# Start-up schedule of the gated FFN: warm-up matmuls, second row's sums of squares, and the first body's down products and results

A Trainium2 kernel in raw Bass, reviewed for correctness before it was run.

## The reference

~~~python
import numpy as np
import jax
import jax.numpy as jnp
def _softmax(x, axis=-1):
    return jax.nn.softmax(x, axis=axis)
def _gelu(x):
    return jax.nn.gelu(x, approximate=True)
def _silu(x):
    return jax.nn.silu(x)
def _sigmoid(x):
    return jax.nn.sigmoid(x)
def _layernorm(x, axis=-1, eps=1e-05):
    m = jnp.mean(x, axis=axis, keepdims=True)
    v = jnp.var(x, axis=axis, keepdims=True)
    return (x - m) / jnp.sqrt(v + eps)
def _scatter_add(tgt, idx, src, axis=0):
    return tgt.at[idx].add(src)
def _segment_sum(src, seg, n):
    return jax.ops.segment_sum(src, seg, n)
kernel_name = 'mk_cond_seq_d1_seqx_r4_5a38b0'
def setup_inputs(seed: int=0):
    np.random.seed(seed)
    _w = jnp.asarray
    def _rec_inputs():
        import jax
        import jax.numpy as jnp
        _rk = jax.random.key(seed)
        x = -0.0003929 + 0.9999 * jax.random.normal(jax.random.fold_in(_rk, 1), (16, 256, 256), jnp.float32)
        _lenS = 256 - jax.random.randint(jax.random.fold_in(_rk, 7), (16,), 0, max(1, 256 // 4) + 1, jnp.int32)
        _lenS2 = 256 - jax.random.randint(jax.random.fold_in(_rk, 8), (16,), 0, max(1, 256 // 4) + 1, jnp.int32)
        cond_256 = -0.0209273 + 1.04763 * jax.random.normal(jax.random.fold_in(_rk, 11), (16, 64), jnp.float32)
        return (x, cond_256)
    x, cond_256 = _rec_inputs()
    def _L0_cond_setup():
        import jax, jax.numpy as jnp
        import numpy as np
        EPS = 1e-06
        def act_quant(x):
            scale = 127.0 / jnp.clip(jnp.max(jnp.abs(x), axis=-1, keepdims=True), 1e-05, None)
            return jnp.clip(jnp.round(x * scale), -128.0, 127.0) / scale
        def weight_quant(w):
            scale = 1.0 / jnp.clip(jnp.mean(jnp.abs(w)), 1e-05, None)
            return jnp.clip(jnp.round(w * scale), -1.0, 1.0) / scale
        key = jax.random.key(seed)
        k0, k1, k2, k3, k4 = jax.random.split(key, 5)
        B, S, D, FF, C = (4, 1024, 256, 1024, 64)
        return {'x': jax.random.normal(k0, (B, S, D), jnp.float32), 'cond': jax.random.normal(k1, (B, C), jnp.float32), 'norm_w': jax.random.normal(k2, (D, C), jnp.float32) * 0.02, 'up_w': jax.random.normal(k3, (2 * FF, D), jnp.float32) * 0.02, 'down_w': jax.random.normal(k4, (D, FF), jnp.float32) * 0.02}
    _L0_cond_all = _L0_cond_setup()
    _L0_cond_in = {k: v for k, v in _L0_cond_all.items() if k in ('norm_w', 'up_w', 'down_w')}
    del _L0_cond_all
    return {'x': x, 'cond_256': cond_256, 'L0_cond_norm_w': _L0_cond_in['norm_w'], 'L0_cond_up_w': _L0_cond_in['up_w'], 'L0_cond_down_w': _L0_cond_in['down_w']}
def reference(x, cond_256, L0_cond_norm_w, L0_cond_up_w, L0_cond_down_w):
    import jax
    import jax.numpy as jnp
    def _L0_cond_ref(x, cond, norm_w, up_w, down_w):
        import jax, jax.numpy as jnp
        import numpy as np
        EPS = 1e-06
        def act_quant(x):
            scale = 127.0 / jnp.clip(jnp.max(jnp.abs(x), axis=-1, keepdims=True), 1e-05, None)
            return jnp.clip(jnp.round(x * scale), -128.0, 127.0) / scale
        def weight_quant(w):
            scale = 1.0 / jnp.clip(jnp.mean(jnp.abs(w)), 1e-05, None)
            return jnp.clip(jnp.round(w * scale), -1.0, 1.0) / scale
        scale = cond @ norm_w.T + 1.0
        ms = jnp.mean(x * x, axis=-1, keepdims=True)
        h = x * (scale[:, None, :] * jax.lax.rsqrt(ms + EPS))
        u = h @ up_w.T
        val, gate = jnp.split(u, 2, axis=-1)
        h = val * jax.nn.gelu(gate, approximate=False)
        hq = h + jax.lax.stop_gradient(act_quant(h) - h)
        wq = down_w + jax.lax.stop_gradient(weight_quant(down_w) - down_w)
        y = hq @ wq.T
        return y + x
    x = _L0_cond_ref(x, cond_256, L0_cond_norm_w, L0_cond_up_w, L0_cond_down_w)
    return x
_drawn_inputs = setup_inputs
def setup_inputs(seed=0):
    import zlib
    import numpy as np
    out = dict(_drawn_inputs(seed))
    spreads = {}
    factors = {'cond_256': 8.0, 'L0_cond_norm_w': 8.0}
    for name, (base, spread) in spreads.items():
        noise = np.random.default_rng([zlib.crc32(name.encode()), seed]).standard_normal(out[name].shape)
        drawn = base * np.exp(spread * noise) if base else spread * noise
        out[name] = jnp.asarray(drawn.astype(out[name].dtype))
    for name, factor in factors.items():
        out[name] = (out[name] * factor).astype(out[name].dtype)
    return out
~~~

## The kernel before

This version passed the check below.

~~~python
from contextlib import ExitStack
import concourse.bass as bass
from concourse import mybir
P = 128
F32 = mybir.dt.float32
F32R = mybir.dt.float32r
BF16 = mybir.dt.bfloat16
FP16 = mybir.dt.float16
I32 = mybir.dt.int32
ALU = mybir.AluOpType
ACT = mybir.ActivationFunctionType
AX = mybir.AxisListType
EPS = 1e-6
CLIP = 1e-5
QMAX = 127.0
ROUND = 1.5 * 2.0 ** 23
FP16_BIAS = 1536.0
ROUND_FP16 = ROUND + 0x6600
WARM_UP = 9
RSQRT_SEED = float(0x5F3759DF)
RSQRT_STEPS = 3
def gated_ffn(nc, x_rows, x_cols, cond_norm_t, up_t, down_t, out_rows):
    bodies, _, K, body_tokens = x_cols.shape
    batches, _, per_batch, D = x_rows.shape
    C = cond_norm_t.shape[0]
    UP_BLOCKS, BLOCK = up_t.shape[1], up_t.shape[3]
    HALVES = UP_BLOCKS // 2
    FF = HALVES * BLOCK
    FCH = FF // P
    TILES = body_tokens // P
    ROWS = TILES // per_batch
    TOK = per_batch * P
    assert K * P == D and FCH * P == FF and bodies * ROWS == batches
    with ExitStack() as ctx:
        def sb(name, shape, dt):
            return ctx.enter_context(nc.sbuf_tensor(name, shape, dt))
        def psum(name, shape, dt):
            return ctx.enter_context(nc.psum_tensor(name, shape, dt))
        def sem(name):
            return ctx.enter_context(nc.semaphore(name))
        x_sb = sb("x_sb", [P, batches, per_batch, D], F32)
        xt_sb = sb("xt_sb", [P, bodies, K, body_tokens], F32)
        up_sb = sb("up_sb", [P, UP_BLOCKS, K, BLOCK], F32)
        down_sb = sb("down_sb", [P, FCH, D], F32)
        cond_norm_sb = sb("cond_norm_sb", [C, batches + D], F32)
        cond_sb = cond_norm_sb[:, 0:batches]
        norm_sb = cond_norm_sb[:, batches:batches + D].rearrange("c (k p) -> c k p", k=K)
        up_hi = sb("up_hi", [P, UP_BLOCKS, K, BLOCK], F32R)
        up_lo = sb("up_lo", [P, UP_BLOCKS, K, BLOCK], F32R)
        xs_hi = sb("xs_hi", [P, ROWS, K, TOK], F32R)
        xs_lo = sb("xs_lo", [P, ROWS, K, TOK], F32R)
        down_round = sb("down_round", [P, FCH, D], F32)
        down_abs = sb("down_abs", [P, FCH, D], F32)
        down_q = sb("down_q", [P, FCH, D], BF16)
        h_q = sb("h_q", [P, 2, FCH, P], BF16)
        gelu = sb("gelu", [P, HALVES, BLOCK], F32)
        h = sb("h", [P, 2, FF + 2], F32)
        h_round = sb("h_round", [P, 2, FF], F32)
        h_int = sb("h_int", [P, 2, FF], BF16)
        scale_sb = sb("scale_sb", [P, K, batches], F32)
        ones = sb("ones", [P, P], F32)
        round_bias = sb("round_bias", [P, 1], F32)
        last_round_bias = sb("last_round_bias", [P, 1], F32)
        ident = sb("ident", [P, P], FP16)
        warm = sb("warm", [P, BLOCK], BF16)
        square = sb("square", [P, TILES, D], F32)
        sumsq = sb("sumsq", [P, TILES], F32)
        ms = sb("ms", [P, TILES], F32)
        rs = sb("rs", [P, TILES], F32)
        rs_quant = sb("rs_quant", [P, TILES], F32)
        rs_next = sb("rs_next", [P, TILES], F32)
        newton = sb("newton", [P, TILES], F32)
        absmax = sb("absmax", [P, 1], F32)
        rowmax = sb("rowmax", [P, 2], F32)
        inverse = sb("inverse", [P, 1], F32)
        quant = sb("quant", [P, 2], F32)
        dequant = sb("dequant", [P, 2], F32)
        down_sum = sb("down_sum", [P, 1], F32)
        down_mean = sb("down_mean", [P, 1], F32)
        down_scale = sb("down_scale", [P, 1], F32)
        down_factor = sb("down_factor", [P, 1], F32)
        LAST_PARTS = [slice(0, BLOCK // 2), slice(BLOCK // 2, BLOCK)]
        gate_ps = [psum(f"gate_ps{c}", [P, BLOCK], F32) for c in range(HALVES)]
        val_ps = [psum(f"val_ps{c}", [P, BLOCK], F32) for c in range(HALVES)]
        last_turn_ps = [ps[:, :].bitcast(FP16) for ps in gate_ps]
        setup_ps = psum("setup_ps", [P, 512], F32)
        last_val_ps = [val_ps[HALVES - 1], setup_ps]
        y_ps = [psum(f"y_ps{n}", [P, 512], F32) for n in range(2)]
        spare_ps = psum("spare_ps", [P, BLOCK], F32)
        first_ps = [[gate_ps[0], val_ps[0], gate_ps[1], val_ps[1]], [setup_ps, spare_ps, y_ps[0], y_ps[1]]]
        cond_loaded = sem("cond_loaded")
        up_loaded = [[sem(f"up_loaded{n}{k}") for k in range(K)] for n in range(UP_BLOCKS)]
        down_loaded = sem("down_loaded")
        xt_first_loaded = [sem(f"xt_first_loaded{k}") for k in range(K)]
        x_first_loaded = sem("x_first_loaded")
        xt_loaded = sem("xt_loaded")
        x_loaded = sem("x_loaded")
        stored = sem("stored")
        sp_passed = sem("sp_passed")
        pool_passed = sem("pool_passed")
        ones_ready = sem("ones_ready")
        bias_ready = sem("bias_ready")
        warm_ready = sem("warm_ready")
        ident_zero = sem("ident_zero")
        ident_ready = sem("ident_ready")
        scale_ps_ready = sem("scale_ps_ready")
        scale_ready = sem("scale_ready")
        up_hi_ready = sem("up_hi_ready")
        up_lo_ready = sem("up_lo_ready")
        down_sum_ready = sem("down_sum_ready")
        down_sum_ps_ready = sem("down_sum_ps_ready")
        down_step = sem("down_step")
        down_scale_ready = sem("down_scale_ready")
        down_round_ready = sem("down_round_ready")
        down_clip_ready = sem("down_clip_ready")
        down_q_ready = sem("down_q_ready")
        sumsq_ready = sem("sumsq_ready")
        ms_ready = sem("ms_ready")
        newton_step = sem("newton_step")
        rs_ready = sem("rs_ready")
        xs_hi_ready = sem("xs_hi_ready")
        xs_first_ready = sem("xs_first_ready")
        xs_ready = sem("xs_ready")
        gate_ready = sem("gate_ready")
        val_ready = sem("val_ready")
        gelu_ready = sem("gelu_ready")
        h_ready = sem("h_ready")
        absmax_ready = sem("absmax_ready")
        rowmax_ready = sem("rowmax_ready")
        inverse_ready = sem("inverse_ready")
        quant_ready = sem("quant_ready")
        dequant_ready = sem("dequant_ready")
        round_ready = sem("round_ready")
        h_int_ready = sem("h_int_ready")
        turned = [sem(f"turned{n}") for n in range(2)]
        y_ready = sem("y_ready")
        y_done = sem("y_done")
        last_val_ready = sem("last_val_ready")
        last_h_ready = sem("last_h_ready")
        last_rounded = [sem(f"last_rounded{c}") for c in range(HALVES)]
        last_turned = [sem(f"last_turned{c}") for c in range(HALVES)]
        last_h_q_ready = [sem(f"last_h_q_ready{c}") for c in range(HALVES)]
        block = ctx.enter_context(nc.Block())
        def wait_alone(engine, semaphore, value, passed):
            engine.wait_ge(semaphore, value)
            engine.sem_inc(passed, 1)
        def of_slot(i, j):
            return i * (TILES // 2) + j // 2
        def products(i, j, c, first):
            return c * 2 + j + 1 if first and j < 2 else (i * TILES + j) * HALVES + c + 1
        def before(i, j):
            return (i, j - 1) if j >= 1 else (i - 1, j - 1 + TILES)
        def two_before(i, j):
            return before(*before(i, j))
        @block.sync
        def _(sp):
            def load_body(i):
                sp.wait_ge(xt_loaded, 16 * i)
                sp.wait_ge(x_loaded, 16 * i)
                sp.dma_start(x_sb[:, bass.ds(i * ROWS, ROWS), :, :],
                             x_rows[bass.ds(i * ROWS, ROWS)].rearrange("b p j d -> p b j d"))\
                    .then_inc(x_loaded, 16)
                sp.dma_start(xt_sb[:, bass.ds(i, 1), :, :].rearrange("p o k t -> p (o k t)"),
                             x_cols[bass.ds(i, 1)].rearrange("o p k t -> p (o k t)"))\
                    .then_inc(xt_loaded, 16)
            def store_row(b):
                sp.wait_ge(y_done, (b + 1) * per_batch)
                sp.dma_start(out_rows[bass.ds(b, 1)].rearrange("o p j d -> (o p) (j d)"),
                             x_sb[:, bass.ds(b, 1), :, :].rearrange("p o j d -> p (o j d)")).then_inc(stored, 16)
            def turn(t, slot, reused):
                if reused:
                    wait_alone(sp, y_ready, t - 1, sp_passed)
                wait_alone(sp, h_int_ready, t + 1, sp_passed)
                sp.dma_start_transpose(h_q[:, slot, :, :], h_int[:, slot, :]).then_inc(turned[slot], 16)
            def body(i, first, load, last):
                for j in range(TILES):
                    if not (last and j == TILES - 1):
                        turn(i * TILES + j, j % 2, not (first and j < 2))
                    if j % per_batch == 1 and not (first and j == 1):
                        store_row(i * ROWS + j // per_batch - 1)
                    if load and j == 1:
                        load_body(i + 2)
            sp.dma_start(cond_norm_sb[:, :], cond_norm_t).then_inc(cond_loaded, 16)
            for n in range(UP_BLOCKS):
                for k in range(K):
                    if n == 0:
                        sp.dma_start(xt_sb[:, 0, k, 0:TOK], x_cols[0, :, k, 0:TOK]).then_inc(xt_first_loaded[k], 16)
                    sp.dma_start(up_sb[:, n, k, :], up_t[:, n, k, :]).then_inc(up_loaded[n][k], 16)
                if n == 0:
                    sp.dma_start(x_sb[:, 0, :, :], x_rows[0]).then_inc(x_first_loaded, 16)
            sp.dma_start(xt_sb[:, 0, :, TOK:body_tokens], x_cols[0, :, :, TOK:body_tokens]).then_inc(xt_loaded, 16)
            sp.dma_start(x_sb[:, 1, :, :], x_rows[1]).then_inc(x_loaded, 16)
            sp.dma_start(down_sb[:, :, :], down_t).then_inc(down_loaded, 16)
            load_body(1)
            body(0, True, True, False)
            with sp.Fori(1, bodies - 2) as i:
                body(i, False, True, False)
            body(bodies - 2, False, False, False)
            body(bodies - 1, False, False, True)
            for j in range(per_batch):
                sp.wait_ge(y_done, (batches - 1) * per_batch + j + 1)
                sp.dma_start(out_rows[batches - 1, :, j, :], x_sb[:, batches - 1, j, :]).then_inc(stored, 16)
            sp.wait_ge(stored, 16 * (batches - 1 + per_batch))
        @block.gpsimd
        def _(pool):
            def rsqrt(chain, tiles):
                v, y, w = ms[:, tiles], rs_next[:, tiles], newton[:, tiles]
                steps = 1 + 4 * RSQRT_STEPS
                nc.gpsimd.tensor_scalar(v, sumsq[:, tiles], 1.0 / D, EPS, ALU.mult, ALU.add).then_inc(ms_ready, 1)
                pool_wait(ms_ready, chain + 1)
                nc.gpsimd.tensor_scalar(y.bitcast(I32), v.bitcast(I32), -0.5, RSQRT_SEED, ALU.mult, ALU.add)\
                    .then_inc(newton_step, 1)
                for n in range(RSQRT_STEPS):
                    at = chain * steps + 4 * n
                    pool_wait(newton_step, at + 1)
                    nc.gpsimd.tensor_tensor(w, y, y, ALU.mult).then_inc(newton_step, 1)
                    pool_wait(newton_step, at + 2)
                    nc.gpsimd.tensor_tensor(w, w, v, ALU.mult).then_inc(newton_step, 1)
                    pool_wait(newton_step, at + 3)
                    nc.gpsimd.tensor_scalar(w, w, -0.5, 1.5, ALU.mult, ALU.add).then_inc(newton_step, 1)
                    pool_wait(newton_step, at + 4)
                    nc.gpsimd.tensor_tensor(y, w, y, ALU.mult).then_inc(newton_step, 1)
                pool_wait(newton_step, (chain + 1) * steps)
            def use_rs(tiles):
                nc.gpsimd.tensor_scalar(rs_quant[:, tiles], rs_next[:, tiles], QMAX, None, ALU.mult)\
                    .then_inc(rs_ready, 1)
                nc.gpsimd.tensor_copy(rs[:, tiles], rs_next[:, tiles]).then_inc(rs_ready, 1)
            def pool_wait(semaphore, value):
                wait_alone(pool, semaphore, value, pool_passed)
            nc.gpsimd.memset(round_bias[:, :], ROUND).then_inc(bias_ready, 1)
            nc.gpsimd.memset(last_round_bias[:, :], ROUND_FP16).then_inc(bias_ready, 1)
            nc.gpsimd.memset(warm[:, :], 0.0).then_inc(warm_ready, 1)
            nc.gpsimd.memset(ones[:, :], 1.0).then_inc(ones_ready, 1)
            nc.gpsimd.memset(ident[:, :], 0.0).then_inc(ident_zero, 1)
            pool.wait_ge(ident_zero, 1)
            nc.gpsimd.affine_select(out=ident[:, :], in_=ident[:, :], compare_op=ALU.not_equal, fill=1.0,
                                    base=0, pattern=[[-1, P]], channel_multiplier=1).then_inc(ident_ready, 1)
            early, late = slice(0, TILES // 2), slice(TILES // 2, TILES)
            pool.wait_ge(sumsq_ready, TILES // 2)
            rsqrt(0, early)
            use_rs(early)
            pool.wait_ge(sumsq_ready, TILES)
            rsqrt(1, late)
            use_rs(late)
            pool.wait_ge(down_loaded, 16)
            pool.wait_ge(down_scale_ready, 1)
            nc.gpsimd.tensor_scalar(down_round[:, :, :], down_sb[:, :, :], down_scale[:, :], ROUND,
                                    ALU.mult, ALU.add).then_inc(down_round_ready, 1)
            with pool.Fori(1, bodies) as i:
                pool_wait(sumsq_ready, (i + 1) * TILES)
                rsqrt(i + 1, slice(0, TILES))
                pool_wait(quant_ready, i * TILES - TILES // 2)
                use_rs(early)
                pool_wait(quant_ready, i * TILES)
                use_rs(late)
        @block.tensor
        def _(pe):
            def parts(b_slot, j):
                tokens = slice((j % per_batch) * P, (j % per_batch + 1) * P)
                for k in range(K):
                    yield k, xs_hi[:, b_slot, k, tokens], up_hi
                    yield k, xs_hi[:, b_slot, k, tokens], up_lo
                    yield k, xs_lo[:, b_slot, k, tokens], up_hi
            def first_products():
                for n in range(UP_BLOCKS):
                    for k in range(K):
                        if n == 0:
                            pe.wait_ge(xs_first_ready, k + 1)
                        pe.wait_ge(up_hi_ready, n * K + k + 1)
                        for j in range(2):
                            out, tokens = first_ps[j][n], slice(j * P, (j + 1) * P)
                            nc.tensor.matmul(out[:, :], xs_hi[:, 0, k, tokens], up_hi[:, n, k, :],
                                             start=(k == 0), stop=False)
                            nc.tensor.matmul(out[:, :], xs_lo[:, 0, k, tokens], up_hi[:, n, k, :],
                                             start=False, stop=False)
                        pe.wait_ge(up_lo_ready, n * K + k + 1)
                        for j in range(2):
                            out, tokens = first_ps[j][n], slice(j * P, (j + 1) * P)
                            mm = nc.tensor.matmul(out[:, :], xs_hi[:, 0, k, tokens], up_lo[:, n, k, :],
                                                  start=False, stop=(k == K - 1))
                            if k == K - 1:
                                mm.then_inc(val_ready if n % 2 else gate_ready, 1)
            def up_product(out, j, n, columns, done):
                every = list(parts(j // per_batch, j))
                for m, (k, x_part, up_part) in enumerate(every):
                    mm = nc.tensor.matmul(out[:, 0:columns.stop - columns.start], x_part, up_part[:, n, k, columns],
                                          start=(m == 0), stop=(m == len(every) - 1))
                mm.then_inc(done, 1)
            def gate_half(i, j, c, first):
                pe.wait_ge(gelu_ready, HALVES * (0 if first and j == 2 else i * TILES + j - 1) + c + 1)
                up_product(gate_ps[c], j, 2 * c, slice(0, BLOCK), gate_ready)
            def val_half(i, j, c, first):
                pe.wait_ge(h_ready, HALVES * (0 if first and j == 2 else i * TILES + j - 1) + c + 1)
                up_product(val_ps[c], j, 2 * c + 1, slice(0, BLOCK), val_ready)
            def last_val_half():
                c = HALVES - 1
                pe.wait_ge(h_ready, HALVES * (bodies * TILES - 1))
                for out, part in zip(last_val_ps, LAST_PARTS):
                    up_product(out, TILES - 1, 2 * c + 1, part, last_val_ready)
            def down_product(i, j, reused):
                t, slot = i * TILES + j, j % 2
                pe.wait_ge(turned[slot], 16 * (of_slot(i, j) + 1))
                if reused:
                    pe.wait_ge(y_done, t - 1)
                for n in range(FCH):
                    mm = nc.tensor.matmul(y_ps[slot][:, 0:D], h_q[:, slot, n, :], down_q[:, n, :],
                                          start=(n == 0), stop=(n == FCH - 1))
                mm.then_inc(y_ready, 1)
            def body(i, first, last):
                for j in range(2 if first else 0, TILES):
                    if j % per_batch == 0:
                        pe.wait_ge(xs_ready, i * ROWS + j // per_batch)
                    gate_half(i, j, 0, first)
                    if first and j == 2:
                        pe.wait_ge(ones_ready, 1)
                        pe.wait_ge(down_sum_ready, 1)
                        pe.wait_ge(gelu_ready, HALVES + 1)
                        nc.tensor.matmul(setup_ps[:, 0:1], ones[:, :], down_sum[:, :], start=True, stop=True)\
                            .then_inc(down_sum_ps_ready, 1)
                    val_half(i, j, 0, first)
                    gate_half(i, j, 1, first)
                    if not first:
                        down_product(*two_before(i, j), True)
                    if last and j == TILES - 1:
                        last_val_half()
                    else:
                        val_half(i, j, 1, first)
                    if first:
                        if j == 2:
                            pe.wait_ge(down_q_ready, 1)
                            pe.wait_ge(gelu_ready, 2 * HALVES)
                        else:
                            pe.wait_ge(h_ready, 2 * HALVES)
                        down_product(0, j - 2, False)
            pe.wait_ge(cond_loaded, 16)
            for k in range(K):
                mm = nc.tensor.matmul(setup_ps[:, k * batches:(k + 1) * batches], norm_sb[:, k, :], cond_sb,
                                      start=True, stop=True)
            mm.then_inc(scale_ps_ready, 1)
            pe.wait_ge(warm_ready, 1)
            for n in range(WARM_UP):
                nc.tensor.matmul(y_ps[0][:, :], warm[:, 0:P], warm[:, :], start=True, stop=True)
            pe.wait_ge(scale_ready, 1)
            first_products()
            body(0, True, False)
            with pe.Fori(1, bodies - 1) as i:
                body(i, False, False)
            body(bodies - 1, False, True)
            down_product(bodies - 1, TILES - 2, True)
            pe.wait_ge(ident_ready, 1)
            slot = (TILES - 1) % 2
            low = h_round[:, slot, :].bitcast(FP16).rearrange("p (f two) -> p f two", two=2)[:, :, 0]
            half = FCH // HALVES
            for c in (1, 0):
                pe.wait_ge(last_rounded[c], 1)
                for n in range(half):
                    f = c * half + n
                    mm = nc.tensor.transpose(last_turn_ps[c][:, n * P:(n + 1) * P], low[:, f * P:(f + 1) * P],
                                             ident[:, :])
                mm.then_inc(last_turned[c], 1)
            pe.wait_ge(y_done, bodies * TILES - 2)
            for c in (1, 0):
                pe.wait_ge(last_h_q_ready[c], 1)
                for n in range(half):
                    f = c * half + n
                    mm = nc.tensor.matmul(y_ps[slot][:, 0:D], h_q[:, slot, f, :], down_q[:, f, :],
                                          start=(f == half), stop=(f == half - 1))
            mm.then_inc(y_ready, 1)
        @block.scalar
        def _(act):
            def sum_of_squares(i, j):
                row = x_sb[:, bass.ds(i * ROWS + j // per_batch, 1), j % per_batch, :]\
                    .rearrange("p o d -> p (o d)")
                nc.scalar.activation(square[:, j, :], row, ACT.Square,
                                     accum_out=sumsq[:, j:j + 1]).then_inc(sumsq_ready, 1)
            def gelu_half(i, j, c, first):
                t = i * TILES + j
                act.wait_ge(gate_ready, products(i, j, c, first))
                if c == 0 and j in (0, TILES // 2):
                    act.wait_ge(rs_ready, 4 * i + (2 if j == 0 else 4))
                if not (first and j == 0):
                    act.wait_ge(h_ready, HALVES * (t - 1) + c + 1)
                gate = first_ps[j][2 * c] if first and j < 2 else gate_ps[c]
                nc.scalar.activation(gelu[:, c, :], gate[:, :], ACT.Gelu,
                                     scale=rs[:, j:j + 1]).then_inc(gelu_ready, 1)
            def round_rows(t, slot, reused):
                act.wait_ge(quant_ready, t + 1)
                if reused:
                    act.wait_ge(h_int_ready, t - 1)
                nc.scalar.activation(h_round[:, slot, :], h[:, slot, 0:FF], ACT.Identity,
                                     scale=quant[:, slot:slot + 1], bias=round_bias[:, :])\
                    .then_inc(round_ready, 1)
            def body(i, first, last):
                for j in range(TILES):
                    t = i * TILES + j
                    if j == 2 and not last:
                        act.wait_ge(x_loaded, 16 * (i + 2))
                        act.wait_ge(ms_ready, i + 2)
                    gelu_half(i, j, 0, first)
                    if first and j == 1:
                        act.wait_ge(x_loaded, 16)
                        for n in range(TILES // 2, TILES):
                            sum_of_squares(i, n)
                        act.wait_ge(down_loaded, 16)
                        nc.scalar.activation(down_abs[:, :, :], down_sb[:, :, :], ACT.Abs,
                                             accum_out=down_sum[:, :]).then_inc(down_sum_ready, 1)
                    if not (first and j == 0):
                        round_rows(t - 1, (j - 1) % 2, not (first and j < 3))
                    if j == 2 and not last:
                        for n in range(TILES):
                            sum_of_squares(i + 1, n)
                    gelu_half(i, j, 1, first)
                    if first and j == 1:
                        act.wait_ge(down_clip_ready, 1)
                        nc.scalar.activation(down_q[:, :, :], down_round[:, :, :], ACT.Copy, bias=-ROUND)\
                            .then_inc(down_q_ready, 1)
            act.wait_ge(bias_ready, 1)
            nc.scalar.activation(gelu[:, 0, 0:1], round_bias[:, :], ACT.Gelu)
            for n in range(UP_BLOCKS):
                for k in range(K):
                    act.wait_ge(up_loaded[n][k], 16)
                    nc.scalar.activation(up_hi[:, n, k, :], up_sb[:, n, k, :], ACT.Copy).then_inc(up_hi_ready, 1)
                if n == 0:
                    act.wait_ge(x_first_loaded, 16)
                    for j in range(TILES // 2):
                        sum_of_squares(0, j)
            body(0, True, False)
            with act.Fori(1, bodies - 1) as i:
                body(i, False, False)
            body(bodies - 1, False, True)
            last = bodies * TILES - 1
            slot = last % 2
            act.wait_ge(quant_ready, last + 1)
            act.wait_ge(h_int_ready, last - 1)
            nc.scalar.activation(h_round[:, slot, 0:BLOCK], h[:, slot, 0:BLOCK], ACT.Identity,
                                 scale=quant[:, slot:slot + 1], bias=last_round_bias[:, :])\
                .then_inc(last_rounded[0], 1)
            act.wait_ge(last_turned[0], 1)
            act.wait_ge(y_ready, last - 1)
            nc.scalar.activation(h_q[:, slot, 0:FCH // HALVES, :].rearrange("p n t -> p (n t)"),
                                 last_turn_ps[0][:, 0:BLOCK], ACT.Copy, bias=-FP16_BIAS)\
                .then_inc(last_h_q_ready[0], 1)
        @block.vector
        def _(dve):
            def scaled_parts(i, row, reused):
                b = i * ROWS + row
                if reused:
                    dve.wait_ge(xt_loaded, 16 * (i + 1))
                if reused:
                    dve.wait_ge(val_ready, (b - ROWS + 1) * per_batch * HALVES)
                tokens = slice(row * TOK, (row + 1) * TOK)
                for k in range(K):
                    xt = xt_sb[:, bass.ds(i, 1), k, tokens].rearrange("p o t -> p (o t)")
                    nc.vector.tensor_scalar(xs_hi[:, row, k, :], xt, scale_sb[:, k, bass.ds(b, 1)], None, ALU.mult)\
                        .then_inc(xs_hi_ready, 1)
                for k in range(K):
                    xt = xt_sb[:, bass.ds(i, 1), k, tokens].rearrange("p o t -> p (o t)")
                    dve.wait_ge(xs_hi_ready, b * K + k + 1)
                    ins = nc.vector.scalar_tensor_tensor(xs_lo[:, row, k, :], xt, scale_sb[:, k, bass.ds(b, 1)],
                                                         xs_hi[:, row, k, :].bitcast(F32), ALU.mult, ALU.subtract)
                ins.then_inc(xs_ready, 1)
            def first_scaled_parts(k):
                dve.wait_ge(xt_first_loaded[k], 16)
                xt, scale = xt_sb[:, 0, k, 0:TOK], scale_sb[:, k, 0:1]
                nc.vector.tensor_scalar(xs_hi[:, 0, k, :], xt, scale, None, ALU.mult).then_inc(xs_hi_ready, 1)
                dve.wait_ge(xs_hi_ready, k + 1)
                nc.vector.scalar_tensor_tensor(xs_lo[:, 0, k, :], xt, scale, xs_hi[:, 0, k, :].bitcast(F32),
                                               ALU.mult, ALU.subtract).then_inc(xs_first_ready, 1)
            def h_half(i, j, c, first):
                t = i * TILES + j
                slot = j % 2
                columns = slice(c * BLOCK, (c + 1) * BLOCK)
                dve.wait_ge(val_ready, products(i, j, c, first))
                dve.wait_ge(gelu_ready, HALVES * t + c + 1)
                if c == 0 and not (first and j < 2):
                    dve.wait_ge(round_ready, t - 1)
                val = first_ps[j][2 * c + 1] if first and j < 2 else val_ps[c]
                nc.vector.tensor_tensor(h[:, slot, columns], val[:, :], gelu[:, c, :], ALU.mult)\
                    .then_inc(h_ready, 1)
                dve.wait_ge(h_ready, HALVES * t + c + 1)
                if c == 0:
                    nc.vector.tensor_reduce(h[:, slot, FF:FF + 1], h[:, slot, columns], AX.X, ALU.max,
                                            apply_absolute_value=True).then_inc(absmax_ready, 1)
                else:
                    dve.wait_ge(absmax_ready, HALVES * t + 1)
                    nc.vector.tensor_reduce(absmax[:, :], h[:, slot, BLOCK:FF + 1], AX.X, ALU.max,
                                            apply_absolute_value=True).then_inc(absmax_ready, 1)
            def last_h_half():
                slot = (TILES - 1) % 2
                t = bodies * TILES - 1
                dve.wait_ge(gelu_ready, HALVES * (t + 1))
                for n, part in enumerate(LAST_PARTS):
                    columns = slice(BLOCK + part.start, BLOCK + part.stop)
                    dve.wait_ge(last_val_ready, n + 1)
                    nc.vector.tensor_tensor(h[:, slot, columns], last_val_ps[n][:, 0:part.stop - part.start],
                                            gelu[:, 1, part], ALU.mult)\
                        .then_inc(last_h_ready, 1)
                    dve.wait_ge(last_h_ready, 2 * n + 1)
                    if n == 0:
                        nc.vector.tensor_reduce(h[:, slot, FF + 1:FF + 2], h[:, slot, columns], AX.X, ALU.max,
                                                apply_absolute_value=True).then_inc(last_h_ready, 1)
                    else:
                        dve.wait_ge(absmax_ready, HALVES * t + 1)
                        nc.vector.tensor_reduce(absmax[:, :], h[:, slot, columns.start:FF + 2], AX.X, ALU.max,
                                                apply_absolute_value=True).then_inc(absmax_ready, 1)
            def row_factors(i, j):
                t = i * TILES + j
                slot = j % 2
                dve.wait_ge(absmax_ready, HALVES * (t + 1))
                nc.vector.tensor_scalar(rowmax[:, slot:slot + 1], absmax[:, :], rs[:, j:j + 1], CLIP,
                                        ALU.mult, ALU.max)\
                    .then_inc(rowmax_ready, 1)
                if j in (0, TILES // 2):
                    dve.wait_ge(rs_ready, 4 * i + (2 if j == 0 else 4))
                dve.wait_ge(rowmax_ready, t + 1)
                nc.vector.reciprocal(inverse[:, :], rowmax[:, slot:slot + 1]).then_inc(inverse_ready, 1)
                dve.wait_ge(inverse_ready, t + 1)
                nc.vector.tensor_tensor(quant[:, slot:slot + 1], rs_quant[:, j:j + 1], inverse[:, :], ALU.mult)\
                    .then_inc(quant_ready, 1)
            def row_results(t, slot):
                nc.vector.tensor_scalar(dequant[:, slot:slot + 1], rowmax[:, slot:slot + 1], down_factor[:, :],
                                        None, ALU.mult).then_inc(dequant_ready, 1)
            def integers(i, j, reused):
                t, slot = i * TILES + j, j % 2
                dve.wait_ge(round_ready, t + 1)
                if reused:
                    dve.wait_ge(turned[slot], 16 * of_slot(i, j))
                nc.vector.tensor_scalar(h_int[:, slot, :], h_round[:, slot, :], -ROUND, None, ALU.add)\
                    .then_inc(h_int_ready, 1)
            def result(i, j):
                t = i * TILES + j
                row = x_sb[:, bass.ds(i * ROWS + j // per_batch, 1), j % per_batch, :]\
                    .rearrange("p o d -> p (o d)")
                dve.wait_ge(y_ready, t + 1)
                dve.wait_ge(dequant_ready, t + 1)
                nc.vector.scalar_tensor_tensor(row, y_ps[j % 2][:, 0:D], dequant[:, j % 2:j % 2 + 1], row,
                                               ALU.mult, ALU.add).then_inc(y_done, 1)
            def body(i, first, last):
                for j in range(TILES):
                    t = i * TILES + j
                    h_half(i, j, 0, first)
                    if first and j == 1:
                        down_weights_scale()
                    if not (first and j == 0):
                        integers(*before(i, j), not (first and j < 3))
                        row_results(t - 1, (j - 1) % 2)
                    if first and j == 1:
                        dve.wait_ge(down_round_ready, 1)
                        nc.vector.tensor_scalar(down_round[:, :, :], down_round[:, :, :], ROUND + 1.0, ROUND - 1.0,
                                                ALU.min, ALU.max).then_inc(down_clip_ready, 1)
                    if j == 0 and not first:
                        scaled_parts(i, 1, True)
                    if j == per_batch and not last:
                        scaled_parts(i + 1, 0, True)
                    if last and j == TILES - 1:
                        last_h_half()
                    else:
                        h_half(i, j, 1, first)
                    row_factors(i, j)
                    if last and j == TILES - 1:
                        slot = j % 2
                        dve.wait_ge(quant_ready, bodies * TILES)
                        dve.wait_ge(h_int_ready, bodies * TILES - 2)
                        nc.vector.tensor_scalar(h_round[:, slot, BLOCK:FF], h[:, slot, BLOCK:FF],
                                                quant[:, slot:slot + 1], ROUND_FP16, ALU.mult, ALU.add)\
                            .then_inc(last_rounded[1], 1)
                    if not (first and j < 2):
                        result(*two_before(i, j))
            def down_weights_scale():
                dve.wait_ge(down_sum_ps_ready, 1)
                nc.vector.tensor_scalar(down_mean[:, :], setup_ps[:, 0:1], 1.0 / (FF * D), CLIP, ALU.mult, ALU.max)\
                    .then_inc(down_step, 1)
                dve.wait_ge(down_step, 1)
                nc.vector.reciprocal(down_scale[:, :], down_mean[:, :]).then_inc(down_scale_ready, 1)
                nc.vector.tensor_scalar(down_factor[:, :], down_mean[:, :], 1.0 / QMAX, None, ALU.mult)\
                    .then_inc(down_step, 1)
                dve.wait_ge(down_step, 2)
            dve.wait_ge(scale_ps_ready, 1)
            nc.vector.tensor_scalar(scale_sb[:, :, :].rearrange("p k b -> p (k b)"), setup_ps[:, 0:K * batches],
                                    1.0, None, ALU.add).then_inc(scale_ready, 1)
            dve.wait_ge(scale_ready, 1)
            for n in range(UP_BLOCKS):
                for k in range(K):
                    if n == 0:
                        first_scaled_parts(k)
                    dve.wait_ge(up_hi_ready, n * K + k + 1)
                    nc.vector.tensor_tensor(up_lo[:, n, k, :], up_sb[:, n, k, :], up_hi[:, n, k, :].bitcast(F32),
                                            ALU.subtract).then_inc(up_lo_ready, 1)
            dve.wait_ge(xt_loaded, 16)
            scaled_parts(0, 1, False)
            body(0, True, False)
            with dve.Fori(1, bodies - 1) as i:
                body(i, False, False)
            body(bodies - 1, False, True)
            last = bodies * TILES - 1
            dve.wait_ge(y_done, last - 1)
            row_results(last, last % 2)
            dve.wait_ge(last_turned[1], 1)
            dve.wait_ge(y_ready, last - 1)
            nc.vector.tensor_scalar(h_q[:, last % 2, FCH // HALVES:FCH, :].rearrange("p n t -> p (n t)"),
                                    last_turn_ps[1][:, 0:BLOCK], -FP16_BIAS, None, ALU.add)\
                .then_inc(last_h_q_ready[1], 1)
            result(bodies - 1, TILES - 2)
            result(bodies - 1, TILES - 1)
def kernel(x, cond_256, L0_cond_norm_w, L0_cond_up_w, L0_cond_down_w):
    import numpy as np
    import concourse.bacc as bacc
    from concourse.bass_utils import run_bass_kernel_spmd
    x, cond, norm_w, up_w, down_w = (np.asarray(a) for a in (x, cond_256, L0_cond_norm_w, L0_cond_up_w,
                                                             L0_cond_down_w))
    batches, seq, d = x.shape
    ff = down_w.shape[1]
    per_batch, k, half, body_rows = seq // P, d // P, ff // 2, 2
    x_rows = x.reshape(batches, P, per_batch, d)
    x_cols = x_rows.reshape(batches // body_rows, body_rows, P, per_batch, k, P).transpose(0, 5, 4, 1, 3, 2)
    x_cols = x_cols.reshape(batches // body_rows, P, k, body_rows * seq)
    up_t = up_w.reshape(2, 2, half, k, P)[::-1].transpose(4, 1, 0, 3, 2).reshape(P, 4, k, half)
    down_t = down_w.reshape(d, ff // P, P).transpose(2, 1, 0)
    cond_norm_t = np.concatenate([cond.T, norm_w.T], axis=1)
    arrays = {"x_rows": x_rows, "x_cols": x_cols, "cond_norm_t": cond_norm_t, "up_t": up_t, "down_t": down_t}
    arrays = {name: np.ascontiguousarray(a) for name, a in arrays.items()}
    nc = bacc.Bacc("TRN2", target_bir_lowering=False, num_devices=1)
    args = [nc.dram_tensor(name, a.shape, mybir.dt.from_np(a.dtype), kind="ExternalInput").ap()
            for name, a in arrays.items()]
    out = nc.dram_tensor("y_rows", x_rows.shape, F32, kind="ExternalOutput").ap()
    gated_ffn(nc, *args, out)
    r = run_bass_kernel_spmd(nc, [arrays], core_ids=[0])
    return r.results[0]["y_rows"].reshape(batches, seq, d)
~~~

## The change

The change shortens the pipeline's start. The warm-up operand is cleared first and ten warm-up matmuls run before the condition projection, so the tensor engine is busy while the first loads arrive. The scalar engine takes the sums of squares of tiles 2 and 3 right after the first gelu half, so the late reciprocal roots are ready sooner. In the first body the down product of tile 0 moves into tile 3's turn, ahead of the last value half, so that the tensor engine does not stall on the quantised down weights; its result on the vector engine moves to tile 3 as well.

~~~diff
--- before.py
+++ after.py
@@ -15,9 +15,9 @@
 QMAX = 127.0
 ROUND = 1.5 * 2.0 ** 23
 FP16_BIAS = 1536.0
 ROUND_FP16 = ROUND + 0x6600
-WARM_UP = 9
+WARM_UP = 10
 RSQRT_SEED = float(0x5F3759DF)
 RSQRT_STEPS = 3
 def gated_ffn(nc, x_rows, x_cols, cond_norm_t, up_t, down_t, out_rows):
     bodies, _, K, body_tokens = x_cols.shape
@@ -226,11 +226,11 @@
                     .then_inc(rs_ready, 1)
                 nc.gpsimd.tensor_copy(rs[:, tiles], rs_next[:, tiles]).then_inc(rs_ready, 1)
             def pool_wait(semaphore, value):
                 wait_alone(pool, semaphore, value, pool_passed)
+            nc.gpsimd.memset(warm[:, :], 0.0).then_inc(warm_ready, 1)
             nc.gpsimd.memset(round_bias[:, :], ROUND).then_inc(bias_ready, 1)
             nc.gpsimd.memset(last_round_bias[:, :], ROUND_FP16).then_inc(bias_ready, 1)
-            nc.gpsimd.memset(warm[:, :], 0.0).then_inc(warm_ready, 1)
             nc.gpsimd.memset(ones[:, :], 1.0).then_inc(ones_ready, 1)
             nc.gpsimd.memset(ident[:, :], 0.0).then_inc(ident_zero, 1)
             pool.wait_ge(ident_zero, 1)
             nc.gpsimd.affine_select(out=ident[:, :], in_=ident[:, :], compare_op=ALU.not_equal, fill=1.0,
@@ -318,29 +318,29 @@
                         nc.tensor.matmul(setup_ps[:, 0:1], ones[:, :], down_sum[:, :], start=True, stop=True)\
                             .then_inc(down_sum_ps_ready, 1)
                     val_half(i, j, 0, first)
                     gate_half(i, j, 1, first)
+                    if first and j == TILES - 1:
+                        pe.wait_ge(down_q_ready, 1)
+                        pe.wait_ge(gelu_ready, 2 * HALVES)
+                        down_product(0, 0, False)
                     if not first:
                         down_product(*two_before(i, j), True)
                     if last and j == TILES - 1:
                         last_val_half()
                     else:
                         val_half(i, j, 1, first)
-                    if first:
-                        if j == 2:
-                            pe.wait_ge(down_q_ready, 1)
-                            pe.wait_ge(gelu_ready, 2 * HALVES)
-                        else:
-                            pe.wait_ge(h_ready, 2 * HALVES)
-                        down_product(0, j - 2, False)
+                    if first and j == TILES - 1:
+                        pe.wait_ge(h_ready, 2 * HALVES)
+                        down_product(0, 1, False)
+            pe.wait_ge(warm_ready, 1)
+            for n in range(WARM_UP):
+                nc.tensor.matmul(y_ps[0][:, :], warm[:, 0:P], warm[:, :], start=True, stop=True)
             pe.wait_ge(cond_loaded, 16)
             for k in range(K):
                 mm = nc.tensor.matmul(setup_ps[:, k * batches:(k + 1) * batches], norm_sb[:, k, :], cond_sb,
                                       start=True, stop=True)
             mm.then_inc(scale_ps_ready, 1)
-            pe.wait_ge(warm_ready, 1)
-            for n in range(WARM_UP):
-                nc.tensor.matmul(y_ps[0][:, :], warm[:, 0:P], warm[:, :], start=True, stop=True)
             pe.wait_ge(scale_ready, 1)
             first_products()
             body(0, True, False)
             with pe.Fori(1, bodies - 1) as i:
@@ -396,12 +396,13 @@
                     if j == 2 and not last:
                         act.wait_ge(x_loaded, 16 * (i + 2))
                         act.wait_ge(ms_ready, i + 2)
                     gelu_half(i, j, 0, first)
-                    if first and j == 1:
+                    if first and j == 0:
                         act.wait_ge(x_loaded, 16)
                         for n in range(TILES // 2, TILES):
                             sum_of_squares(i, n)
+                    if first and j == 1:
                         act.wait_ge(down_loaded, 16)
                         nc.scalar.activation(down_abs[:, :, :], down_sb[:, :, :], ACT.Abs,
                                              accum_out=down_sum[:, :]).then_inc(down_sum_ready, 1)
                     if not (first and j == 0):
@@ -563,9 +564,11 @@
                         dve.wait_ge(h_int_ready, bodies * TILES - 2)
                         nc.vector.tensor_scalar(h_round[:, slot, BLOCK:FF], h[:, slot, BLOCK:FF],
                                                 quant[:, slot:slot + 1], ROUND_FP16, ALU.mult, ALU.add)\
                             .then_inc(last_rounded[1], 1)
-                    if not (first and j < 2):
+                    if first and j == TILES - 1:
+                        result(0, 0)
+                    if not (first and j < 3):
                         result(*two_before(i, j))
             def down_weights_scale():
                 dve.wait_ge(down_sum_ps_ready, 1)
                 nc.vector.tensor_scalar(down_mean[:, :], setup_ps[:, 0:1], 1.0 / (FF * D), CLIP, ALU.mult, ALU.max)\
~~~

## The check

The check is the build for the chip, then a run in the instruction-level simulator with its race detector on. The run must end, and the outputs must be finite and agree with the reference within bounds. The ways it can end:

A. it passes
B. a data race: two accesses to the same memory (SBUF, PSUM or DRAM) that nothing orders, a PSUM bank conflict among them
C. a semaphore race: a wait that different increments can meet, or an increment or clear that is not ordered with a wait and can change what the wait sees
D. deadlock or hang: instructions wait on each other for ever, whether the build finds the cycle, the simulator stops, or the run times out
E. NaN or inf turns up in an output or on the way
F. wrong values: finite, but they differ from the reference by more than the check allows
G. a read of memory that was never written or still holds another tile's data, or an access out of bounds
H. the build refuses the kernel: no space, an operand or instruction that the hardware rules do not allow, or a check of the builder such as low-precision accumulation
I. the chip stops the program with an error

## The review, before the run

Sizes: bodies = 8, TILES = 4, ROWS = 2, per_batch = 2, HALVES = 2, K = 2, FCH = 8. Tile t of body 0 is j.

**Least trusted: `dequant`, two slots, against the delayed `result(0, 0)`.**
- `row_results(t - 1, (j - 1) % 2)` writes `dequant[:, slot]`. `result` reads `dequant[:, j % 2:j % 2 + 1]`.
- Before the change, turn j wrote the slot of tile j-1 and then ran the result of tile j-2, which uses the other slot.
- Vector order in body 0 is now as follows.
  - j=1: `row_results(0, 0)` puts tile 0's factor in slot 0, and `dequant_ready` becomes 1.
  - j=2: `row_results(1, 1)` fills slot 1, count 2. No result runs.
  - j=3: `row_results(2, 0)` overwrites slot 0 with tile 2's factor, count 3. At the end of the turn come `result(0, 0)` and `result(0, 1)`.
- `result(0, 0)` waits for `dequant_ready` >= 1, which is long met, and multiplies tile 0's `y_ps[0]` by tile 2's row factor. No other copy survives: `rowmax[:, 0]` was also replaced by `row_factors(0, 2)`.
- `result(0, 1)` reads slot 1, still tile 1's, and is right. From body 1 on the distance is two again. Only tile 0 is wrong: 128 rows of batch 0, scaled by maxima of batch 1.
- Size: the scale vector has spread near 10.7, so u is near 3.4, h near 8 and y near 3. Row maxima of h from different tokens and batches differ by tens of percent. The error is of order 1 in outputs of order 3, on 128 of 4096 rows. It is finite and far above rounding.

**Would the detector report that first?** Writer and reader are both on the vector engine. Between them `h_half(0, 3, 1)` issues a later vector instruction and waits for its `h_ready` of 8. The kernel already relies on a later increment covering earlier instructions, since `ins.then_inc(xs_ready, 1)` covers both k. The accesses are ordered; only the value is wrong.

**PSUM banks.**
- `y_ps[0]`: the warm-up writes are followed on the same engine by `first_products` with `start=(k == 0)`. Tile 1's gate is read by `gelu_ready` 4, and `down_product(0, 0)` waits for 2 * HALVES = 4. `down_product(0, 2)` waits for `y_done` 1. Safe.
- `y_ps[1]`: tile 1's value half is read by `h_ready` 4, which is waited for before `down_product(0, 1)`. Safe.
- `setup_ps`: the condition product, `scale_ready`, then tile 1's gate, then `gelu_ready` 3 before the down sum. Safe.

**Deadlock.**
- `down_product(0, 0)` needs `turned[0]` 16, from tile 0's integers at j=1, and `down_q_ready`, whose chain goes through the down-sum matmul of tile 2. Both precede it.
- SP's turn of tile 2 needs `y_ready` 1 and `h_int_ready` 3. The vector engine gives the latter before it waits for `val_ready` 8. No cycle.
- `integers(0, 2)` waits for `turned[0]` 16, which needs no down product. Tile 3's turn needs `y_ready` 2, which follows `val_half(0, 3, 1)`. Safe.

**Sums of squares.**
- They now follow `gelu_half(0, 0, 0)`, which waits for `rs_ready` 2, so the pool has passed its wait for `sumsq_ready` 2. Counts remain 2 then 4.
- `x_loaded` 16 comes from the load of row 1, and `load_body(1)` waits for it before adding more.
- Body 1's sums still wait for `ms_ready` 2.

**Other buffers.**
- `h_q` slot 0 is rewritten only after `y_ready` 1.
- `h_round` and `h_int` waits are unchanged.
- `warm` is guarded by `warm_ready`, and `round_bias` remains the first increment of `bias_ready`.
- Shapes, dtypes and allocations do not change, and nothing unwritten is read.

Chances: A 3%, B 3%, C 1%, D 2%, E 0.5%, F 89%, G 0.5%, H 0.5%, I 0.5%.

Forecast: F.

## The result

The version gave wrong values.

~~~text
output 0 (16, 256, 256): relative error 9.314e-02 (under 2e-2 is asked for); farthest at (0, 116, 200): -31.132408142089844 for -9.589826583862305
~~~

## The repair

A later version passed the same check. Against the failing version:

~~~diff
--- before.py
+++ after.py
@@ -16,7 +16,7 @@
 ROUND = 1.5 * 2.0 ** 23
 FP16_BIAS = 1536.0
 ROUND_FP16 = ROUND + 0x6600
-WARM_UP = 10
+WARM_UP = 4, 7
 RSQRT_SEED = float(0x5F3759DF)
 RSQRT_STEPS = 3
 def gated_ffn(nc, x_rows, x_cols, cond_norm_t, up_t, down_t, out_rows):
@@ -261,6 +261,9 @@
                     yield k, xs_hi[:, b_slot, k, tokens], up_hi
                     yield k, xs_hi[:, b_slot, k, tokens], up_lo
                     yield k, xs_lo[:, b_slot, k, tokens], up_hi
+            def warm_up(count):
+                for n in range(count):
+                    nc.tensor.matmul(y_ps[0][:, :], warm[:, 0:P], warm[:, :], start=True, stop=True)
             def first_products():
                 for n in range(UP_BLOCKS):
                     for k in range(K):
@@ -333,13 +336,13 @@
                         pe.wait_ge(h_ready, 2 * HALVES)
                         down_product(0, 1, False)
             pe.wait_ge(warm_ready, 1)
-            for n in range(WARM_UP):
-                nc.tensor.matmul(y_ps[0][:, :], warm[:, 0:P], warm[:, :], start=True, stop=True)
+            warm_up(WARM_UP[0])
             pe.wait_ge(cond_loaded, 16)
             for k in range(K):
                 mm = nc.tensor.matmul(setup_ps[:, k * batches:(k + 1) * batches], norm_sb[:, k, :], cond_sb,
                                       start=True, stop=True)
             mm.then_inc(scale_ps_ready, 1)
+            warm_up(WARM_UP[1])
             pe.wait_ge(scale_ready, 1)
             first_products()
             body(0, True, False)
@@ -542,6 +545,9 @@
                     h_half(i, j, 0, first)
                     if first and j == 1:
                         down_weights_scale()
+                    if first and j == TILES - 1:
+                        result(0, 0)
+                        dve.wait_ge(y_done, 1)
                     if not (first and j == 0):
                         integers(*before(i, j), not (first and j < 3))
                         row_results(t - 1, (j - 1) % 2)
@@ -565,8 +571,6 @@
                         nc.vector.tensor_scalar(h_round[:, slot, BLOCK:FF], h[:, slot, BLOCK:FF],
                                                 quant[:, slot:slot + 1], ROUND_FP16, ALU.mult, ALU.add)\
                             .then_inc(last_rounded[1], 1)
-                    if first and j == TILES - 1:
-                        result(0, 0)
                     if not (first and j < 3):
                         result(*two_before(i, j))
             def down_weights_scale():
~~~

## Which parts matter

Each of these was run through the same check:

- only the part of the repair at lines 264 to 264 (from `def first_products():`) of the failing version: gave wrong values, as before
- only the part of the repair at lines 545 to 545 (from `if not (first and j == 0):`) of the failing version: failed with a data race ("PsumBankConflict: PSUM bank conflict (core 0): PE WRITE(y_ps0) and the earlier DVE READ(y_ps0) both use PSUM bank 5, partitions 0-31, and nothing orders them: the earlier instruction is DVE instruction #61 and engine PE is only synchronized with DVE instructions through #54. Two engines may not access one 2048-byte PSUM bank within the same 32-partition quadrant at the same time, reads included and whether or not their bytes overlap (here partitions 0-127 on DVE and 0-127 on PE): the bank is one single-ported RAM per partition and the hardware does not a")
- only the part of the repair at lines 568 to 569 (from `if first and j == TILES - 1:`) of the failing version: deadlocked ("DeadlockException: Deadlock detected! / simulate(): machine quiescent with 6 timeline(s) still parked — deadlock: /   core 0 I-1005: parked on SemWait { wait: SyncWait { sync_type: semaphore, id: 155, ant_name: Some("y_done"), wait_mode: sem_ge_imm, wait_value: Some(30), wait_reg: None }, receive_overhead_ns: 12 }")
- the repair without its part at lines 343 to 343 (from `pe.wait_ge(scale_ready, 1)`) of the failing version: passed the check
- the repair without its part at lines 545 to 545 (from `if not (first and j == 0):`) of the failing version: deadlocked ("DeadlockException: Deadlock detected! / simulate(): machine quiescent with 6 timeline(s) still parked — deadlock: /   core 0 I-1006: parked on SemWait { wait: SyncWait { sync_type: semaphore, id: 155, ant_name: Some("y_done"), wait_mode: sem_ge_imm, wait_value: Some(30), wait_reg: None }, receive_overhead_ns: 12 }")
- the repair without its part at lines 568 to 569 (from `if first and j == TILES - 1:`) of the failing version: failed with a data race ("PsumBankConflict: PSUM bank conflict (core 0): PE WRITE(y_ps0) and the earlier DVE READ(y_ps0) both use PSUM bank 5, partitions 0-31, and nothing orders them: the earlier instruction is DVE instruction #61 and engine PE is only synchronized with DVE instructions through #54. Two engines may not access one 2048-byte PSUM bank within the same 32-partition quadrant at the same time, reads included and whether or not their bytes overlap (here partitions 0-127 on DVE and 0-127 on PE): the bank is one single-ported RAM per partition and the hardware does not a")

## Why

**The fault.** `dequant` has two slots, and the change lets a row's factor be overwritten before its only reader runs.

- The writer is `row_results`, which puts tile t-1's factor in slot `(j - 1) % 2`.
- The reader is `result`, which takes `dequant[:, j % 2:j % 2 + 1]`.

In body 0 of the failing version the vector engine's order is:

1. Turn 1: `row_results(0, 0)` puts tile 0's factor in slot 0.
2. Turn 2: `row_results(1, 1)` fills slot 1. `if not (first and j < 3):` skips the result that used to run here.
3. Turn 3: `row_results(2, 0)` puts tile 2's factor in slot 0.
4. Turn 3, at its end: `result(0, 0)` multiplies tile 0's product by tile 2's factor, then `result(0, 1)` reads slot 1 correctly.

`dve.wait_ge(dequant_ready, t + 1)` asks for 1 and finds 3. It shows that tile 0's factor was written, not that it is still there.

The reported element fits. `x_rows` is `x.reshape(batches, P, per_batch, d)`, so sequence row 116 is partition 58, j = 0, and batch 0 with j = 0 is tile 0. The output is -31.13 for -9.59. Since x is added unscaled and not printed, the ratio of the two factors is only known to be about three.

**The repair.** Two parts act together. The insertion at line 545 runs `result(0, 0)` before `row_results(2, 0)`, followed by `dve.wait_ge(y_done, 1)`. The deletion at lines 568 to 569 removes the late call. This restores the right factor, so it is a cure.

The part runs show that neither half works alone.

- **Insertion without the deletion:** `result(0, 0)` runs twice.
  - Counted from 1, vector instructions before body 0 number 17. Turns 0 to 3 begin after 17, 24, 37 and 50.
  - The early result is then #53, `integers(0, 2)` is #54 and the late result is #61.
  - `down_product(0, 2)` waits for `y_done` 1, met by #53, and for `turned[0]` 32, which follows #54. Nothing makes it wait for #61, which still reads `y_ps[0]`. That matches the message's "through #54".
- **Deletion without the insertion:** no `result(0, 0)` remains, so `y_done` stays one short.
  - After body 7 it is 29. On the vector engine `dve.wait_ge(y_done, last - 1)`, which asks for 30, stands before `result(bodies - 1, TILES - 2)`, the next increment.
  - The engine waits for an increment behind its own wait. The tensor engine's final wait and `store_row(14)` also ask for 30; the message does not say whose wait it prints.

**Unrelated lines.** The `warm_up` helper alone left wrong values, and the repair without `warm_up(WARM_UP[1])` passed. The warm-up split has nothing to do with the fault.

**Not settled.** The two vector parts alone, with `WARM_UP = 10`, were not run. The repair without its `dve.wait_ge(y_done, 1)` was not run. The list of wrong elements is not shown, so that only tile 0 is wrong rests on the code.

## On a chip

Yes: the vector engine's own program order overwrites the factor before it is read, so a chip would also return finite wrong values for tile 0, and no error would be expected. This rests on the code and on the Trainium skill's PSUM page, which calls VectorE's queue strict FIFO; no chip run is shown.

## The review in hindsight

The review was right and chose the right letter. The deciding step was to write out the vector engine's turns with slot numbers: "`row_results(2, 0)` overwrites slot 0 with tile 2's factor, count 3. At the end of the turn come `result(0, 0)` and `result(0, 1)`." It also asked whether the detector would speak first, and rejected that because a later vector instruction had been waited for in between; the run reported wrong values and no race.

Its size estimate is a typical one: "Row maxima of h from different tokens and batches differ by tens of percent. The error is of order 1 in outputs of order 3". The worst element is off by more than 21, which needs factors about three times apart. The estimate says nothing of such extreme elements, and the conclusion did not depend on them.

## What to carry to other kernels

When a consumer is moved later in a rotated schedule, list every buffer it reads and count how many times each slot is written before the new place; two slots hold only two outstanding values. A "ready" wait of the `>=` kind shows at most that a value was produced, not that it is still there, and accesses ordered on one engine can give wrong values without any race report. When moving an instruction that increments a semaphore, remove the old copy and add the new one together: here one too many gave a PSUM bank conflict, and one too few a deadlock at the kernel's end.
